# Gated cross-attention with rotary embedding, then a gated feed-forward with scaled weights

A Trainium2 kernel in raw Bass, and a series of changes to it. Each change is traced through the code, then its result is given.

The kernel runs 16 batches of cross-attention, one batch per step of 16 slots, and then a gated feed-forward over groups of four batches. In each slot the tensor engine writes numbered items (projections, transposed score products, output mixes) into the three PSUM banks `st_ps`, and the scalar engine reads each item out with a bias, an Exp or a copy. `ST_NO` gives every item its number; its bank (but for the last mix, which goes to a feed-forward bank) is that number modulo three, `st_full` counts the items written and `st_read` the items read, so both counts are right only if the two queues follow the list's order. A separate bank, `pv_ps`, accumulates probabilities times values and also serves the warm-up and gate products. GpSimd rotates and splits projections, normalises inputs, scales heads and adds residuals, while the vector engine takes statistics and maxima and the SP queue moves data through DRAM, all ordered by semaphores.

## The inputs

The reference program's inputs, by name, type and shape:

~~~text
x: float32 [16, 128, 512]
ctx_2048: float32 [16, 128, 512]
g_xattn: float32 [1]
g_ffn: float32 [1]
L0_xattn_Wq: float32 [128, 128]
L0_xattn_bq: float32 [128]
L0_xattn_Wk: float32 [128, 128]
L0_xattn_bk: float32 [128]
L0_xattn_Wv: float32 [128, 128]
L0_xattn_bv: float32 [128]
L0_xattn_Wo: float32 [128, 128]
L0_xattn_bo: float32 [128]
L0_ffn_gate_up_packed: int32 [2816, 64]
L0_ffn_gate_up_scales: float16 [4, 2816]
L0_ffn_down_packed: int32 [512, 176]
L0_ffn_down_scales: float16 [11, 512]
~~~

## The kernel

This version passes the check below. Parts that the changes do not touch are left out, as marked.

~~~python
from contextlib import ExitStack
import numpy as np
import concourse.bass as bass
from concourse import mybir
ALU = mybir.AluOpType
ACT = mybir.ActivationFunctionType
AXIS_X = mybir.AxisListType.X
F32 = mybir.dt.float32
F32R = mybir.dt.float32r
BF16 = mybir.dt.bfloat16
F16 = mybir.dt.float16
FP8E3 = mybir.dt.float8e3
U32 = mybir.dt.uint32
P = 128
B = 16
T = 512
HEADS = 8
KC = P // HEADS
ROT = KC // 2
KT = T // P
INNER = 1408
IT = INNER // P
GU = 2 * INNER // P
LN_EPS = 1e-5
RMS_EPS = 1e-6
SCORE_SCALE = KC ** -0.5
STACK = 64
MAX_ROWS = 2
DATA_ROWS = 3 * KC
QUAD = 4
QUADS = HEADS // QUAD
PAIRS = HEADS // 2
GROUP = 4
GU_COLS = 2 * INNER
GU_WORDS, DN_WORDS = KT * GU_COLS // 4, IT * T // 4
BIT_STEPS = 3
SCALE_AT, DN_AT, GU_AT = 2, 3, 10
X_GAIN = 2.0 ** 11
SLOTS = 2 * QUADS * KT
SPANS = QUADS * KT
ST_BANKS, S_BANKS = 3, 2
X_TILES, C_TILES, PROBS = 8, 4, 3
MIX_AT, ROT_AT, PASS_AT, V_AT, INVERT_AT = 5, 2, 3, 11, 9
AHEAD_PROJ = 3
IMG_ROWS, K_ROW0 = 102, 49
GROUPS = B // GROUP
FIRST_TURN, TAIL_AT, WARM = 12, 3, 9
BANKS = 4
NT = (B // GROUP) * IT
LAG = 2
H_RING = 3
STATS_AT, EVAC_AT, SQUARE_AT, ROOT_AT, NORM_AT, OUT_AT, TURN_AT = 1, 2, 3, 5, 5, 6, IT - KT
STEP_ROWS = 6
def score_of(slot):
    return slot // KT, slot % KT
def weight_of(slot):
    span, jj = divmod(slot, 2)
    quad, kt = divmod(span, KT)
    return span, quad, kt, jj
def transposed_items():
    items = []
    for n in range(AHEAD_PROJ):
        items += [("rot", n), ("pass", n)]
    items.append(("v", 0))
    for b in range(B):
        for slot in range(SLOTS):
            if slot == V_AT and b + 1 < B:
                items.append(("v", b + 1))
            items += [("weight", b, 2 * slot), ("weight", b, 2 * slot + 1)]
            if slot == ROT_AT and b + AHEAD_PROJ < B:
                items.append(("rot", b + AHEAD_PROJ))
            if slot == PASS_AT and b + AHEAD_PROJ < B:
                items.append(("pass", b + AHEAD_PROJ))
            if slot == MIX_AT and b >= 2:
                items.append(("mix", b - 2))
    items += [("mix", B - 2), ("mix", B - 1)]
    return items
def score_items():
    return [("score", b, slot) for b in range(B) for slot in range(SLOTS)]
ST_NO = {item: n for n, item in enumerate(transposed_items())}
S_NO = {item: n for n, item in enumerate(score_items())}
def feed_forward(nc, ctx, d, keep, tiles):
    sb = lambda name, shape, dt: ctx.enter_context(nc.sbuf_tensor(name, shape, dt))
    sem = lambda name: ctx.enter_context(nc.semaphore(name))
# ... lines 85 to 130 left out
    def store(sp, g):
        for j in range(GROUP):
            sp.wait_ge(y_ok, g * GROUP + j + 1)
            sp.dma_start(d["out"][g * GROUP + j], y_out[g % 2][:, j]).then_inc(stored[g % 2], 16)
# ... lines 135 to 144 left out
    def join(dve, T_):
        dve.wait_ge(up_read, 4 * T_ + 4)
        dve.wait_ge(silu_ok, T_ + 1)
        nc.vector.tensor_tensor(hidden[T_ % 2], up[T_ % 2], silu[T_ % 2], ALU.mult).then_inc(hid_ok, 1)
# ... lines 149 to 184 left out
    def normalise(engine, ops, g, j):
        engine.wait_ge(negated, g + 1)
        engine.wait_ge(inv, g + 1)
        if g:
            engine.wait_ge(turned, g * KT)
        ops.tensor_scalar(xn[:, j, :], xg[g][:, j, :], neg_mean[:, j:j + 1], rstd[:, 1, j:j + 1],
                          ALU.add, ALU.mult).then_inc(normed, 1)
    def input_rest(dve, g, k):
        dve.wait_ge(x_heads, g * KT + k + 1)
        nc.vector.tensor_tensor(x_rest[g % 2][:, k], gu_ps[turn_bank(g, k)], x_head[g % 2][:, k], ALU.subtract).then_inc(x_rests, 1)
    def first_input_head(dve, k):
        dve.wait_ge(turned, k + 1)
        nc.vector.tensor_copy(x_head[0][:, k], gu_ps[turn_bank(0, k)]).then_inc(x_heads, 1)
# ... lines 198 to 251 left out
    def pool_step(pool, T_):
        for n in two:
            pool.wait_ge(gate_read, 4 * T_ + 2 * n + 2)
            if T_:
                pool.wait_ge(gate_ok, T_)
            nc.gpsimd.tensor_tensor(pair[:, n], parts[T_ % 2][:, 2 * n], parts[T_ % 2][:, 2 * n + 1], ALU.add).then_inc(pairs_ok, 1)
        pool.wait_ge(pairs_ok, 2 * T_ + 2)
        if T_ >= 2:
            pool.wait_ge(silu_ok, T_ - 1)
        nc.gpsimd.tensor_tensor(gate[T_ % 2], pair[:, 0], pair[:, 1], ALU.add).then_inc(gate_ok, 1)
        g, t = divmod(T_, IT)
        if g and t == ROOT_AT - 1:
            root(pool, g - 1)
        if g + 1 < groups and t == NORM_AT - 1:
            invert_dev(pool, g + 1)
        if g + 1 < groups and NORM_AT <= t < NORM_AT + 2:
            for j in (2 * (t - NORM_AT), 2 * (t - NORM_AT) + 1):
                normalise(pool, nc.gpsimd, g + 1, j)
# ... lines 270 to 286 left out
    def input_head(act, g, k):
        act.wait_ge(turned, g * KT + k + 1)
        nc.scalar.activation(x_head[g % 2][:, k], gu_ps[turn_bank(g, k)], ACT.Copy).then_inc(x_heads, 1)
# ... lines 290 to 337 left out
    def gate_up(pe, T_, n):
# ... lines 339 to 350 left out
        for moving, first in ((x_head, True), (x_rest, False)):
            last = nc.tensor.matmul(gu_ps[n % BANKS], gu_vals[:, k, col:col + P], moving[g % 2][:, k],
                                    start=first, stop=not first)
        last.then_inc(up_done if is_up else gate_done, 1)
    def project_down(pe, T_):
        g, t = divmod(T_, IT)
        pe.wait_ge(h_heads, T_ + 1)
        pe.wait_ge(h_rests, T_ + 1)
        for j in range(GROUP):
# ... lines 360 to 368 left out
            if t == IT - 1 and j < GROUP - 1:
                last.then_inc(y_done, 1)
        last.then_inc(down, 1)
    return {"xg": xg, "xg_in": xg_in, "gu_ps": gu_ps, "gate_read": gate_read, "stored": stored, "store": store,
            "turn_inputs": turn_inputs, "gate_up": gate_up, "project_down": project_down, "scalar_step": scalar_step,
# ... lines 374 to 376 left out
def attend(nc, d, keep):
    with ExitStack() as ctx:
        sb = lambda name, shape, dt: ctx.enter_context(nc.sbuf_tensor(name, shape, dt))
        ps = lambda name, shape, dt: ctx.enter_context(nc.psum_tensor(name, shape, dt))
        sem = lambda name: ctx.enter_context(nc.semaphore(name))
        two = range(2)
        halves = (slice(0, P // 2), slice(P // 2, P))
        halves_t = (slice(0, T // 2), slice(T // 2, T))
        wq, wk, wv, wo = (sb(n, [P, P], F32) for n in ("wq", "wk", "wv", "wo"))
        bias = sb("qk_bias", [P, 2], F32)
        scale = sb("qk_scale", [P, 1], F32)
        bias_v = sb("bias_v", [P, 1], F32)
        ones_row = sb("ones_row", [1, P], F32)
        cos = sb("cos", [P, T], F32)
        bias_o, gate_bias = sb("bias_o", [P, 1], F32), sb("gate_bias", [P, 1], F32)
        gate_in = sb("gate_in", [1, 2], F32)
        xt_all = sb("xt_all", [P, X_TILES, T], F32)
        xt = [xt_all[:, n] for n in range(X_TILES)]
        xn = sb("xn", [P, T], F32)
        stats, moments, rstd = sb("stats", [P, 6], F32), sb("moments", [P, 2], F32), sb("rstd", [P, 1], F32)
        variance, power = sb("variance", [P, 1], F32), keep["power"]
        neg_mean = sb("neg_mean", [P, 1], F32)
# ... lines 399 to 401 left out
        split_rest = sb("split_rest", [P, 2, T], F32R)
        v_all = sb("v_all", [P, 2, KT, QUAD, QUADS, 2 * KC], F32)
        v_ones = [v_all[:, p] for p in two]
        probs = [sb(f"probs{n}", [P, QUAD, T], F32) for n in range(PROBS)]
        max_rows = [sb(f"max_rows{h}", [P, 1 + MAX_ROWS, 2 * 2 * KT], F32R) for h in two]
        max_lines = [sb(f"max_lines{h}", [P, 32], F32R) for h in two]
        pv_all = sb("pv_all", [P, 2, 2, T], F32)
        pv_sb = [[pv_all[:, h, p] for p in two] for h in two]
        sums = [sb(f"sums{p}", [P, 32], F32) for p in two]
        scale_of = sb("scale_of", [P, T], F32)
        heads_out = sb("heads_out", [P, T], F32)
        attn = sb("attn", [P, T], F32)
        gu_bits, dn_bits = keep["gu_bits"], sb("dn_bits", [P, DN_WORDS], U32)
        magnitude = sb("magnitude", [P, DN_WORDS], U32)
        gu_sc16 = sb("gu_sc16", [P, KT, GU], F16)
        dn_sc16 = [sb(f"dn_sc16_{p}", [P, T], F16) for p in two]
        dn_full = sb("dn_full", [P, T], F32)
        st_ps = [ps(f"st_ps{r}", [P, T], F32) for r in range(ST_BANKS)]
        s_ps = [ps(f"s_ps{r}", [P, 2, T], F32) for r in range(S_BANKS)]
        pv_ps = ps("pv_ps", [P, T], F32)
        gates_in = sem("gates_in")
# ... lines 423 to 467 left out
        max_in = [[sem(f"max_in{p}{h}") for h in two] for p in two]
        pv_done = sem("pv_done")
        pv_out = [sem(f"pv_out{h}") for h in two]
        sums_in = [sem(f"sums_in{h}") for h in two]
        inverses = sem("inverses")
        inverse_out = sem("inverse_out")
        inverse_in = sem("inverse_in")
        merged = [sem(f"merged{p}") for p in two]
        heads_ok = sem("heads_ok")
        x_ok = keep["x_ok"]
        x_stored = keep["x_stored"]
        WEIGHTS, TABLES = 16 * 3, 16 * 2
        PARTS = 16 * 4
        HALF = 16 * 2
        turn = lambda n: n // 2 + 1
        columns = lambda quad: slice(2 * quad, 2 * quad + 2)
        last_weight = lambda b, quad: ST_NO["weight", b, (quad + 1) * 2 * SLOTS // QUADS - 1] + 1
        image, max_dram, inv_dram = keep["image"], keep["max_dram"], keep["inv_dram"]
        with ExitStack() as attention:
            over = lambda name, shape, dt: attention.enter_context(nc.sbuf_tensor(name, shape, dt))
# ... lines 488 to 506 left out
        with nc.Block() as block:
# ... lines 508 to 511 left out
            def load_context(sp, n):
                if n >= C_TILES:
                    sp.wait_ge(st_full, ST_NO["v", n - C_TILES] + 1)
                sp.dma_start(ct[n % C_TILES][:], d["ctx"][n]).then_inc(c_in[n % C_TILES], 16)
            def load_inputs(sp, n):
                load_x(sp, n)
                load_context(sp, n)
# ... lines 519 to 552 left out
            def load_max(sp, n, h):
                sp.wait_ge(max_out[h], 16 * (n + 1))
                for odd in two:
                    row = STACK * odd + DATA_ROWS
                    sp.dma_start(q_stack[n % 2][row:row + MAX_ROWS, columns(h), :].bitcast(F32).rearrange("r j t -> r (j t)"),
                                 max_dram[n, h, :, odd].rearrange("r i e -> r (i e)")).then_inc(max_in[n % 2][h], 16)
            def gather_sums(sp, b, h):
                sp.wait_ge(pv_out[h], b + 1)
                if b >= 2:
                    sp.wait_ge(inverse_out, 16 * QUADS * (b - 1))
                first = KC if h == 0 else 0
                sp.dma_start(sums[b % 2][64 * h:64 * h + 64, :], pv_sb[h][b % 2][first:P:2 * KC, :]).then_inc(sums_in[h], 16)
            def merge_quads(sp, b):
                sp.wait_ge(sums_in[0], 16 * (b + 1))
                for j in range(QUAD):
                    rows = slice(2 * KC * j + KC, 2 * KC * (j + 1))
                    sp.dma_start(pv_sb[0][b % 2][rows, :], pv_sb[1][b % 2][rows, :]).then_inc(merged[b % 2], 16)
            def store_inverse(sp, b):
                sp.wait_ge(inverses, b + 1)
                for h in two:
                    sp.dma_start(inv_dram[b, :, h, :], sums[b % 2][64 * h:64 * h + 64, :]).then_inc(inverse_out, 16)
            def load_inverse(sp, b):
                sp.wait_ge(inverse_out, 16 * QUADS * (b + 1))
                if b:
                    sp.wait_ge(heads_ok, b)
                sp.dma_start(scale_of[:], inv_dram[b].rearrange("j h t -> (j h) t").unsqueeze(1).to_broadcast(
                    [HEADS, KC, T])).then_inc(inverse_in, 16)
            def store_x(sp, b):
                sp.wait_ge(x_ok, b + 1)
                if b >= 2:
                    sp.wait_ge(x_stored[b % 2], turn(b - 2) * 16)
                sp.dma_start(keep["x_dram"][b], xt[b % X_TILES]).then_inc(x_stored[b % 2], 16)
            def load_group(sp, g):
                for stored_p in x_stored:
                    sp.wait_ge(stored_p, 16 * (g + 1) * (GROUP // 2))
                rows = keep["x_dram"][g * GROUP:(g + 1) * GROUP].rearrange("j p t -> p j t")
                sp.dma_start(ffn["xg"][g], rows).then_inc(ffn["xg_in"][g], 16)
            def load_down_scale(sp, t):
                if t >= 2:
                    sp.wait_ge(dn_product, t - 1)
                sp.dma_start(dn_sc16[t % 2][:], d["down_scales"][t].rearrange("(a h) -> a h", a=1).to_broadcast([P, T])).then_inc(dn_sc_in[t % 2], 16)
            def store_projection(sp, n, w):
                store_head(sp, n, w)
                store_rest(sp, n, w)
            def sync_step(sp, b):
                nxt, proj_n = b + 1 < B, b + AHEAD_PROJ
                if not nxt:
                    sp.wait_ge(st_full, last_weight(B - 2, 1))
                    load_group(sp, 0)
                store_max(sp, b, 1)
# ... lines 603 to 647 left out
            def _(sp):
                load_inputs(sp, 0)
                for out, name in ((wq, "wqT"), (wk, "wkT"), (bias, "qk_bias")):
                    sp.dma_start(out[:], d[name]).then_inc(weights_in, 16)
                for out, name in ((cos, "cos"), (sin, "sin")):
                    sp.dma_start(out[:], d[name]).then_inc(table_in, 16)
                load_inputs(sp, 1)
                load_inputs(sp, 2)
                load_inputs(sp, 3)
                store_projection(sp, 0, 0)
                store_rest(sp, 0, 1)
                sp.wait_ge(ones_set, 2)
                for j in range(PAIRS):
                    load_first(sp, j)
                for w in two:
                    store_projection(sp, 1, w)
                store_max(sp, 0, 0)
                load_half(sp, 1, 0)
                load_max(sp, 0, 0)
                for w in two:
                    store_projection(sp, 2, w)
                load_x(sp, 4)
                for b in range(B):
                    sync_step(sp, b)
                gather_sums(sp, B - 1, 1)
                merge_quads(sp, B - 1)
                sp.wait_ge(pv_done, B * SPANS)
                load_group(sp, 1)
                store_inverse(sp, B - 1)
                load_inverse(sp, B - 1)
                for g in range(GROUPS):
                    ffn["store"](sp, g)
                for stored_p in ffn["stored"]:
                    sp.wait_ge(stored_p, 16 * B // 2)
# ... lines 682 to 691 left out
            def project_rot(pe, n):
                out = st_bank(pe, ("rot", n))
                pe.wait_ge(normed, n + 1)
                pe.wait_ge(c_in[n % C_TILES], 16 * (n // C_TILES + 1))
                for rows, w, x in ((halves[0], wq, xn), (halves[1], wk, ct[n % C_TILES])):
                    last = nc.tensor.matmul(out[rows], w[:, halves[0]], x[:], start=True, stop=True)
                last.then_inc(st_full, 1)
            def project_pass(pe, n):
                out = st_bank(pe, ("pass", n))
                for rows, w, x in ((halves[0], wq, xn), (halves[1], wk, ct[n % C_TILES])):
                    last = nc.tensor.matmul(out[rows], w[:, halves[1]], x[:], start=True, stop=True)
                last.then_inc(st_full, 1)
            def project_v(pe, n):
                out = st_bank(pe, ("v", n))
                for k in range(KT):
                    last = nc.tensor.matmul(out[:, k * P:(k + 1) * P], ct[n % C_TILES][:, k * P:(k + 1) * P], wv[:],
                                            start=True, stop=True)
                last.then_inc(st_full, 1)
            def score(pe, n, slot):
                j, qt = score_of(slot)
                p = n % 2
                if n == 0:
                    if qt == 0:
                        pe.wait_ge(first_in[j], HALF)
                elif slot % (SLOTS // QUADS) == 0:
                    pe.wait_ge(half_in[p][j // 2], HALF * ((n + 1) // 2))
                out = s_bank(pe, ("score", n, slot))
                for odd in two:
                    rows = slice(STACK * odd, STACK * odd + DATA_ROWS)
                    last = nc.tensor.matmul(out[:, odd, :], q_stack[p][rows, j, qt * P:(qt + 1) * P], k_stack[p][rows, j, :],
                                            start=True, stop=True)
                last.then_inc(s_full, 1)
            def weigh(pe, b, slot):
                span, quad, kt, jj = weight_of(slot)
                p, j = b % 2, 2 * quad + jj
                if slot % (SLOTS // QUADS) == 0:
                    pe.wait_ge(max_in[p][quad], 16 * 2 * turn(b))
                for odd in two:
                    rows = slice(STACK * odd, STACK * odd + DATA_ROWS + MAX_ROWS)
                    out = st_bank(pe, ("weight", b, 2 * slot + odd))
                    nc.tensor.matmul(out[:], k_stack[p][rows, j, kt * P:(kt + 1) * P], q_stack[p][rows, j, :],
                                     start=True, stop=True).then_inc(st_full, 1)
            def values(pe, b, span, part):
                quad, kt = divmod(span, KT)
                at = b * SPANS + span
                cols = halves_t[part]
                pe.wait_ge(st_read, ST_NO["weight", b, 4 * span + 3] + 1)
                if kt == 0 and part == 0:
                    if quad == 0:
                        pe.wait_ge(st_read, ST_NO["v", b] + 1)
                        if b == 0:
                            pe.wait_ge(consts, 6)
                        if b:
                            pe.wait_ge(pv_out[1], b)
                    else:
                        pe.wait_ge(pv_out[0], b + 1)
                for j in range(QUAD):
                    last = nc.tensor.matmul(pv_ps[2 * KC * j:2 * KC * (j + 1), cols], v_ones[b % 2][:, kt, j, quad, :],
                                            probs[at % PROBS][:, j, cols], start=(kt == 0 and part == 0), stop=(kt == KT - 1 and part == 1))
                if part == 1:
                    last.then_inc(pv_done, 1)
            def mix(pe, b):
                if b < B - 1:
                    out = st_bank(pe, ("mix", b))[:]
                else:
                    pe.wait_ge(ffn["gate_read"], 4 * TAIL_AT + 3)
                    out = ffn["gu_ps"][0]
                pe.wait_ge(heads_ok, b + 1)
                nc.tensor.matmul(out, wo[:], heads_out[:], start=True, stop=True).then_inc(st_full, 1)
            def tensor_step(pe, b):
                for slot in range(SLOTS):
                    if b + 1 < B:
                        score(pe, b + 1, slot)
                        if slot == V_AT:
                            project_v(pe, b + 1)
                    weigh(pe, b, slot)
                    if slot == ROT_AT and b + AHEAD_PROJ < B:
                        project_rot(pe, b + AHEAD_PROJ)
                    if slot == PASS_AT and b + AHEAD_PROJ < B:
                        project_pass(pe, b + AHEAD_PROJ)
                    if slot == MIX_AT and b >= 2:
                        mix(pe, b - 2)
                    if slot >= 3:
                        values(pe, b, (slot - 3) // 2, (slot - 3) % 2)
                    elif slot == 0 and b:
                        values(pe, b - 1, SPANS - 2, 1)
                    elif b:
                        values(pe, b - 1, SPANS - 1, slot - 1)
                    if b == B - 1 and FIRST_TURN <= slot < FIRST_TURN + KT:
                        if slot == FIRST_TURN:
                            pe.wait_ge(s_read, B * SLOTS)
                        ffn["turn_inputs"](pe, 0, slot - FIRST_TURN)
            def tensor_feed(pe, T_):
                g, t = divmod(T_, IT)
                if T_ < NT:
                    for n in range(2 if T_ == 0 else 0, 2 * KT):
                        if T_ == 0 and n == KT:
                            pe.wait_ge(gu_turned, 2 * BIT_STEPS)
                        if T_ == TAIL_AT + 1 and n == 0:
                            pe.wait_ge(st_read, ST_NO["mix", B - 1] + 1)
                        ffn["gate_up"](pe, T_, n)
                if T_ == 0:
# ... lines 794 to 798 left out
                if T_ == LAG:
                    pe.wait_ge(dn_rested, IT)
                    pe.wait_ge(st_read, ST_NO["mix", B - 2] + 1)
                    pe.wait_ge(pv_out[1], B)
                if T_ >= LAG:
                    ffn["project_down"](pe, T_ - LAG)
            @block.tensor
            def _(pe):
                pe.wait_ge(values_set, 1)
                ones = v_ones[0].rearrange("p k j q c -> p (k j q c)")
                for _ in range(WARM):
                    nc.tensor.matmul(pv_ps[:, 0:P], ones[:, 0:P], ones[:, 0:P], start=True, stop=True)
                pe.wait_ge(weights_in, WEIGHTS)
                project_rot(pe, 0)
                project_pass(pe, 0)
                for n in (1, 2):
                    project_rot(pe, n)
                    project_pass(pe, n)
                for slot in range(SLOTS):
                    score(pe, 0, slot)
                    if slot == 3:
                        pe.wait_ge(wv_in, 16)
                        project_v(pe, 0)
                    if slot == 5:
                        pe.wait_ge(wo_in, 16 * 4)
                        nc.tensor.matmul(pv_ps[:, 0:1], wo[:], bias_v[:], start=True, stop=True).then_inc(spread, 1)
                    if slot == 6:
                        pe.wait_ge(gates_in, 32)
                        pe.wait_ge(consts, 5)
                        nc.tensor.matmul(pv_ps[:, 2:4], ones_row[:], gate_in[:], start=True, stop=True).then_inc(spread, 1)
                for b in range(B):
                    tensor_step(pe, b)
                pe.wait_ge(gu_turned, BIT_STEPS)
                for n in two:
                    ffn["gate_up"](pe, 0, n)
                values(pe, B - 1, SPANS - 2, 1)
                for part in two:
                    values(pe, B - 1, SPANS - 1, part)
                for T_ in range(NT + LAG):
                    tensor_feed(pe, T_)
            def bias_half(act, n, w):
                item = ST_NO[("rot", "pass")[w], n]
                act.wait_ge(st_full, item + 1)
                if n >= 2:
                    act.wait_ge(rests[w], n - 1)
                nc.scalar.activation(proj[n % 2][:, w], st_ps[item % ST_BANKS][:], ACT.Identity, bias=bias[:, w:w + 1],
                                     scale=scale[:]).then_inc(st_read, 1)
            def exponential(act, b, tile):
                item = ST_NO["weight", b, tile]
                span, odd = tile // 4, tile % 2
                at = b * SPANS + span
                act.wait_ge(st_full, item + 1)
                if tile % 4 == 0 and at >= PROBS:
                    act.wait_ge(pv_done, at - PROBS + 1)
                nc.scalar.activation(probs[at % PROBS][:, tile % 4, :], st_ps[item % ST_BANKS][:], ACT.Exp).then_inc(st_read, 1)
            def values_out(act, b, h):
                act.wait_ge(pv_done, b * SPANS + (h + 1) * KT)
                if b >= 2:
                    act.wait_ge(heads_ok, b - 1)
                nc.scalar.activation(pv_sb[h][b % 2], pv_ps[:], ACT.Copy).then_inc(pv_out[h], 1)
            def take_v(act, n):
                item = ST_NO["v", n]
                act.wait_ge(st_full, item + 1)
                if n == 0:
                    act.wait_ge(values_set, 2)
                if n >= 2:
                    act.wait_ge(pv_done, (n - 1) * SPANS)
                out = v_ones[n % 2].rearrange("p k j q (a c) -> p (k j) (q a) c", a=2)[:, :, 0:4:3, :]
                nc.scalar.activation(out, st_ps[item % ST_BANKS][:].rearrange("p (x q c) -> p x q c", q=QUADS, c=KC), ACT.Copy).then_inc(st_read, 1)
            def gate(act, b):
                item = ST_NO["mix", b]
                act.wait_ge(st_full, item + 1)
                if b:
                    act.wait_ge(x_ok, b)
                else:
                    act.wait_ge(consts, 6)
                bank = st_ps[item % ST_BANKS][:] if b < B - 1 else ffn["gu_ps"][0]
                nc.scalar.activation(attn[:], bank, ACT.Identity, bias=gate_bias[:],
                                     scale=keep["gates"][:, 0:1]).then_inc(st_read, 1)
            def scalar_step(act, b):
                for slot in range(SLOTS):
                    if slot == 3 and b:
                        values_out(act, b - 1, 1)
                    if slot == 11:
                        values_out(act, b, 0)
                    if slot == V_AT and b + 1 < B:
                        take_v(act, b + 1)
                    for odd in two:
                        exponential(act, b, 2 * slot + odd)
                    if slot == ROT_AT and b + AHEAD_PROJ < B:
                        bias_half(act, b + AHEAD_PROJ, 0)
                    if slot == PASS_AT and b + AHEAD_PROJ < B:
                        bias_half(act, b + AHEAD_PROJ, 1)
                    if slot == MIX_AT and b >= 2:
                        gate(act, b - 2)
            @block.scalar
            def _(act):
                nc.scalar.preload_act_table_set("exp_and_others")
                act.dma_start(wv[:], d["wvT"]).then_inc(wv_in, 16)
                for n, name in enumerate(("g_xattn", "g_ffn")):
                    act.dma_start(gate_in[:, n:n + 1], d[name].rearrange("(a n) -> a n", a=1)).then_inc(gates_in, 16)
                act.wait_ge(consts, 4)
                for n in range(AHEAD_PROJ):
                    if n == 1:
                        store_head(act, 0, 1)
                    bias_half(act, n, 0)
                    bias_half(act, n, 1)
                    if n == 0:
                        for out, name in ((wo, "woT"), (keep["ident"], "ident")):
                            act.dma_start(out[:], d[name]).then_inc(wo_in, 16)
                        for out, name in ((bias_v, "bv"), (bias_o, "bo")):
                            act.dma_start(out[:], d[name].rearrange("(p a) -> p a", a=1)).then_inc(wo_in, 16)
                        act.dma_start(gu_sc16[:], d["gate_up_scales"]).then_inc(scales_in, 16)
                take_v(act, 0)
                act.wait_ge(spread, 2)
                nc.scalar.activation(keep["gates"][:], pv_ps[:, 2:4], ACT.Tanh).then_inc(gated, 1)
                for b in range(B):
                    scalar_step(act, b)
                nc.scalar.preload_act_table_set("silu_and_others")
                values_out(act, B - 1, 1)
                act.wait_ge(scales_ok, 2)
                for T_ in range(NT + 1):
                    ffn["scalar_step"](act, T_)
                    if T_ == 0:
                        gate(act, B - 2)
                    if T_ == TAIL_AT:
                        gate(act, B - 1)
                    if T_ == IT - KT - 1:
                        act.wait_ge(heads_ok, B)
                ffn["last_squares"](act)
            def rotate(engine, ops, n):
                engine.wait_ge(st_read, ST_NO["pass", n] + 1)
                if n:
                    engine.wait_ge(rotated[1], n)
                tile = proj[n % 2]
                ops.tensor_tensor(cross[:], tile[:], sin[:], ALU.mult).then_inc(crossed, 1)
                engine.wait_ge(crossed, n + 1)
                ops.tensor_tensor(tile[:], tile[:], cos[:].unsqueeze(1).to_broadcast([P, 2, T]), ALU.mult).then_inc(cosine, 1)
                engine.wait_ge(cosine, n + 1)
            def split(engine, ops, n, w):
                tile = proj[n % 2][:, w]
                ops.tensor_tensor(tile, tile, cross[:, 1 - w], ALU.add).then_inc(rotated[w], 1)
                engine.wait_ge(rotated[w], n + 1)
                if n:
                    engine.wait_ge(stored[w], PARTS * n)
                ops.tensor_copy(split_head[:, w], tile).then_inc(heads[w], 1)
                engine.wait_ge(heads[w], n + 1)
                ops.tensor_tensor(split_rest[:, w], tile, split_head[:, w].bitcast(F32), ALU.subtract).then_inc(rests[w], 1)
            def inverse_dev(pool, n):
                pool.wait_ge(stat, n * 2 + 2)
                if n:
                    pool.wait_ge(normed, n)
                nc.gpsimd.tensor_scalar(variance[:], moments[:, 1:2], LN_EPS, None, ALU.add).then_inc(guarded, 1)
                pool.wait_ge(guarded, n + 1)
                if n == 0:
                    pool.wait_ge(power_set, 1)
                nc.gpsimd.tensor_tensor(rstd[:], variance[:], power[:, 0:1], ALU.pow).then_inc(dev, 1)
            def normalise(engine, ops, n):
                engine.wait_ge(dev, n + 1)
                engine.wait_ge(negated, n + 1)
                if n:
                    engine.wait_ge(st_full, ST_NO["pass", n - 1] + 1)
                ops.tensor_scalar(xn[:], xt[n % X_TILES], neg_mean[:], rstd[:], ALU.add, ALU.mult).then_inc(normed, 1)
            def scale_heads(engine, ops, b):
                engine.wait_ge(inverse_in, 16 * (b + 1))
                if b:
                    engine.wait_ge(st_full, ST_NO["mix", b - 1] + 1)
                engine.wait_ge(merged[b % 2], 16 * QUAD * turn(b))
                ops.tensor_tensor(heads_out[:], pv_sb[0][b % 2], scale_of[:], ALU.mult).then_inc(heads_ok, 1)
            def residual(engine, ops, b):
                engine.wait_ge(st_read, ST_NO["mix", b] + 1)
                x = xt[b % X_TILES]
                ops.tensor_tensor(x, x, attn[:], ALU.add).then_inc(x_ok, 1)
            def statistics(dve, n):
                dve.wait_ge(x_in[n % X_TILES], 16 * (n // X_TILES + 1))
                if n:
                    dve.wait_ge(normed, n)
                nc.vector.bn_stats(stats[:], xt[n % X_TILES]).then_inc(stat, 1)
                dve.wait_ge(stat, n * 2 + 1)
                nc.vector.bn_aggr(moments[:], stats[:]).then_inc(stat, 1)
                dve.wait_ge(stat, n * 2 + 2)
                nc.vector.tensor_scalar(neg_mean[:], moments[:, 0:1], -1.0, None, ALU.mult).then_inc(negated, 1)
            def rotate_first(dve):
                tile = proj[0]
                dve.wait_ge(st_read, ST_NO["rot", 0] + 1)
                nc.vector.tensor_tensor(cross[:, 0], tile[:, 0], sin[:, 0], ALU.mult).then_inc(crossed_first, 1)
                dve.wait_ge(crossed_first, 1)
                nc.vector.tensor_tensor(tile[:, 0], tile[:, 0], cos[:], ALU.mult).then_inc(cosine_first, 1)
                dve.wait_ge(st_read, ST_NO["pass", 0] + 1)
                nc.vector.tensor_tensor(cross[:, 1], tile[:, 1], sin[:, 1], ALU.mult).then_inc(crossed, 1)
                dve.wait_ge(cosine_first, 1)
                dve.wait_ge(crossed, 1)
                split(dve, nc.vector, 0, 0)
                nc.vector.tensor_tensor(tile[:, 1], tile[:, 1], cos[:], ALU.mult).then_inc(cosine, 1)
                dve.wait_ge(cosine, 1)
                split(dve, nc.vector, 0, 1)
# ... lines 995 to 1000 left out
            def turn_max(dve, n, h):
                dve.wait_ge(s_read, S_NO["score", n, (h + 1) * SLOTS // QUADS - 1] + 1)
                plain = max_rows[h][:].bitcast(F32)
                nc.vector.tensor_reduce(max_rows[h][:, 1], plain[:, 0].rearrange("p (i a) -> p i a", a=1), AXIS_X, ALU.max,
                                        negate=True).then_inc(max_head[h], 1)
                dve.wait_ge(max_head[h], n + 1)
                with nc.allow_low_precision(reason="two addends, rounded once to the row that the product reads"):
# ... lines 1008 to 1046 left out
            def turn_gate_up(dve, piece):
                for step in range(BIT_STEPS):
                    turn_nibbles(dve, gu_bits, step, slice(piece * DN_WORDS, (piece + 1) * DN_WORDS), BIT_STEPS * piece, gu_turned)
            @block.vector
            def _(dve):
                for tile in v_ones:
                    nc.vector.memset(tile, 1.0).then_inc(values_set, 1)
                nc.vector.memset(scale[halves[0], :], SCORE_SCALE).then_inc(consts, 1)
                nc.vector.memset(scale[halves[1], :], 1.0).then_inc(consts, 1)
                statistics(dve, 0)
                dve.wait_ge(weights_in, WEIGHTS)
                dve.wait_ge(consts, 2)
                for column in two:
                    nc.vector.tensor_scalar(bias[:, column:column + 1], bias[:, column:column + 1], scale[:], None,
                                            ALU.mult).then_inc(consts, 1)
                normalise(dve, nc.vector, 0)
                nc.vector.memset(ones_row[:], 1.0).then_inc(consts, 1)
                dve.wait_ge(table_in, TABLES)
                rotate_first(dve)
                for n in (1, 2):
                    statistics(dve, n)
                    normalise(dve, nc.vector, n)
                statistics(dve, 3)
                dve.wait_ge(scales_in, 16)
                nc.vector.tensor_scalar(keep["gu_sc"][:, :, 0:IT], gu_sc16[:, :, 0:IT], 4.0 / X_GAIN, None, ALU.mult).then_inc(scales_ok, 1)
                nc.vector.tensor_scalar(keep["gu_sc"][:, :, IT:GU], gu_sc16[:, :, IT:GU], 16.0 / X_GAIN, None, ALU.mult).then_inc(scales_ok, 1)
                for slot in range(SLOTS):
                    maxima(dve, 0, slot)
                    if slot == 7:
                        turn_max(dve, 0, 0)
                dve.wait_ge(gated, 1)
                nc.vector.scalar_tensor_tensor(gate_bias[:], pv_ps[:, 0:1], bias_o[:], keep["gates"][:, 0:1], ALU.add,
                                               ALU.mult).then_inc(consts, 1)
                for b in range(B - 1):
                    vector_step(dve, b)
                turn_max(dve, B - 1, 1)
                dve.wait_ge(gu_in, 32 * KT)
                turn_gate_up(dve, 0)
                for j in range(GROUP):
                    ffn["statistics"](dve, 0, j)
                invert_sums(dve, B - 2)
                for j in range(GROUP):
                    ffn["normalise"](dve, nc.vector, 0, j)
                turn_gate_up(dve, 1)
                for k in range(KT):
                    ffn["first_input_head"](dve, k)
                    ffn["input_rest"](dve, 0, k)
                dve.wait_ge(scales_ok, 2)
                for T_ in range(NT + 1):
                    ffn["vector_step"](dve, T_)
                    if T_ == 0:
                        invert_sums(dve, B - 1)
                ffn["last_finish"](dve)
            def pool_step(pool, b):
                proj_n = b + AHEAD_PROJ
                if proj_n < B:
                    rotate(pool, nc.gpsimd, proj_n)
                    for w in two:
                        split(pool, nc.gpsimd, proj_n, w)
                if b + 4 < B:
                    inverse_dev(pool, b + 4)
                    normalise(pool, nc.gpsimd, b + 4)
                if b >= 2:
                    residual(pool, nc.gpsimd, b - 2)
                if b:
                    scale_heads(pool, nc.gpsimd, b - 1)
                if DN_AT <= b < DN_AT + IT:
                    scale_down(pool, b - DN_AT)
            def scale_down(pool, t):
# ... lines 1116 to 1119 left out
                vals = dn_bits[:].bitcast(FP8E3)[:, t * T:(t + 1) * T]
                nc.gpsimd.tensor_tensor(dn_full[:], vals, dn_sc16[t % 2][:], ALU.mult).then_inc(dn_product, 1)
                pool.wait_ge(dn_product, t + 1)
                nc.gpsimd.tensor_copy(keep["dn_head"][:, t, :], dn_full[:]).then_inc(dn_headed, 1)
                pool.wait_ge(dn_headed, t + 1)
                nc.gpsimd.tensor_tensor(keep["dn_rest"][:, t, :], dn_full[:], keep["dn_head"][:, t, :].bitcast(F32),
                                        ALU.subtract).then_inc(dn_rested, 1)
            @block.gpsimd
            def _(pool):
                nc.gpsimd.memset(power[:], -0.5).then_inc(power_set, 1)
                for tile in k_stack:
                    nc.gpsimd.memset(tile.bitcast(F32), 1.0).then_inc(ones_set, 1)
                inverse_dev(pool, 0)
                for n in (1, 2):
                    inverse_dev(pool, n)
                pool.wait_ge(table_in, TABLES)
                for n in (1, 2):
                    rotate(pool, nc.gpsimd, n)
                    for w in two:
                        split(pool, nc.gpsimd, n, w)
                inverse_dev(pool, 3)
                normalise(pool, nc.gpsimd, 3)
                for b in range(B - 1):
                    pool_step(pool, b)
                residual(pool, nc.gpsimd, B - 3)
                ffn["invert_dev"](pool, 0)
                scale_heads(pool, nc.gpsimd, B - 2)
                for T_ in range(NT):
                    ffn["pool_step"](pool, T_)
                    if T_ == 0:
                        residual(pool, nc.gpsimd, B - 2)
                    if T_ == TAIL_AT - 1:
                        scale_heads(pool, nc.gpsimd, B - 1)
                    if T_ == TAIL_AT:
                        residual(pool, nc.gpsimd, B - 1)
                for part in two:
                    ffn["last_root"](pool, part)
def build(nc, d):
    with ExitStack() as ctx:
        sb = lambda name, shape, dt: ctx.enter_context(nc.sbuf_tensor(name, shape, dt))
        keep = {
# ... lines 1161 to 1165 left out
            "x_stored": [ctx.enter_context(nc.semaphore(f"x_stored{p}")) for p in range(2)],
            "x_ok": ctx.enter_context(nc.semaphore("x_ok")),
            "gates": sb("gates", [P, 2], F32),
            "power": sb("power", [P, GROUP], F32),
            "image": nc.dram_tensor("image", [B, IMG_ROWS, HEADS, T], F32).ap(),
            "max_dram": nc.dram_tensor("max_scratch", [B, QUADS, MAX_ROWS, 2, 2 * KT, P], F32).ap(),
            "inv_dram": nc.dram_tensor("inverse_scratch", [B, QUAD, QUADS, T], F32).ap(),
            "x_dram": nc.dram_tensor("x_scratch", [X_TILES, P, T], F32).ap(),
        }
        attend(nc, d, keep)
def kernel(**inputs):
# ... lines 1177 to 1206 left out
    d = {name: nc.dram_tensor(name + "_dram", v.shape, mybir.dt.from_np(v.dtype), kind="ExternalInput").ap()
         for name, v in arrays.items()}
    d["out"] = nc.dram_tensor("out_dram", (B, P, T), F32, kind="ExternalOutput").ap()
# ... lines 1210 to 1213 left out
~~~

## The check

Each version is built for the chip and then run in the instruction-level simulator with its race detector on. The run must end, and the outputs must be finite and agree with the reference within bounds. A version can fail by a data race (a PSUM bank conflict among them), a semaphore race, a deadlock, NaN or inf, wrong values, a read of memory that it has not written, or a refusal by the build. The simulator fills memory that was never written with NaN and refuses most reads of bytes that still belong to an earlier tile.

## Change 1, to the kernel above

~~~diff
--- before.py
+++ after.py
@@ -762,9 +762,9 @@
                 for slot in range(SLOTS):
                     if b + 1 < B:
                         score(pe, b + 1, slot)
-                        if slot == V_AT:
-                            project_v(pe, b + 1)
                     weigh(pe, b, slot)
+                    if slot == V_AT and b + 1 < B:
+                        project_v(pe, b + 1)
                     if slot == ROT_AT and b + AHEAD_PROJ < B:
                         project_rot(pe, b + AHEAD_PROJ)
                     if slot == PASS_AT and b + AHEAD_PROJ < B:
~~~

The change makes `tensor_step` issue `project_v` after `weigh` in slot `V_AT`, and leaves `transposed_items` and `scalar_step` as they were. Two things are to be checked: whether the `st_full` count that `take_v` awaits is reached only after `project_v` has written its bank, and whether each `st_bank` wait around that slot still covers the last read of the bank it hands out.

`transposed_items` numbers `("v", 1)` 31 and the two weights of batch 0, slot 11, 32 and 33. `tensor_step` now writes 32, then 33, then 31, and each adds one to `st_full`, which stands at 31 before them. The count becomes 32 with the first weight product, 33 with the second, and 34 only with the last matmul of `project_v`.

`take_v(act, 1)` comes before both `exponential` calls in the scalar engine's slot 11 and awaits `item + 1` = 32. The weight product of item 32 releases it, while the four matmuls of `project_v` into `st_ps[1]` (31 % 3 = 1) are still to be issued. The Copy reads that bank with nothing ordering it after those writes.

At the second place the reads keep the list's order 31, 32, 33, so `st_read` counts 32, 33 and 34 stand for those items. Item 34, the next user of bank 1, is covered by 32, and items 28 to 30 are read before. That side holds; the unordered pair is the write by `project_v` and the read by `take_v`.

Verdict: it fails with a data race.

Result: the version failed with a data race.

~~~text
PsumBankConflict: PSUM bank conflict (core 0): Activation READ(st_ps1) and the earlier PE WRITE(st_ps1) both use PSUM bank 1, partitions 0-31, and nothing orders them: the earlier instruction is PE instruction #147 and engine Activation is only synchronized with PE instructions through #142. Two engines may not access one 2048-byte PSUM bank within the same 32-partition quadrant at the same time, reads included and whether or not their bytes overlap (here partitions 0-127 on PE and 0-127 on Activation): the bank is one single-ported RAM per partition and the hardware does not arbitrate. On trn2 the NEFF runs to completion and NRT reports TRAINIUM_NC_ERROR_TYPE_PSUM_COLLISION (NRT_EXEC_COMPLETED_WITH_ERR, code 1004), a colliding read can return corrupted data and a colliding Activation or DVE write is mostly dropped; measured for every pairing of a PE write, an Activation read or write and a DVE read or write in one block, clean across quadrants and across banks. Order the two with a semaphore wait, or put them on different banks. (neuron-cc's scheduler fences such pairs, in a pass concourse does not run; Tile serializes the accesses to each PSUM bank.)
[cut]
~~~

## Change 2, to the kernel above

~~~diff
--- before.py
+++ after.py
@@ -40,7 +40,7 @@
 SPANS = QUADS * KT
 ST_BANKS, S_BANKS = 3, 2
 X_TILES, C_TILES, PROBS = 8, 4, 3
-MIX_AT, ROT_AT, PASS_AT, V_AT, INVERT_AT = 5, 2, 3, 11, 9
+MIX_AT, ROT_AT, PASS_AT, V_AT, INVERT_AT = 6, 3, 3, 11, 9
 AHEAD_PROJ = 3
 IMG_ROWS, K_ROW0 = 102, 49
 GROUPS = B // GROUP
@@ -64,9 +64,9 @@
     items.append(("v", 0))
     for b in range(B):
         for slot in range(SLOTS):
+            items += [("weight", b, 2 * slot), ("weight", b, 2 * slot + 1)]
             if slot == V_AT and b + 1 < B:
                 items.append(("v", b + 1))
-            items += [("weight", b, 2 * slot), ("weight", b, 2 * slot + 1)]
             if slot == ROT_AT and b + AHEAD_PROJ < B:
                 items.append(("rot", b + AHEAD_PROJ))
             if slot == PASS_AT and b + AHEAD_PROJ < B:
@@ -762,9 +762,9 @@
                 for slot in range(SLOTS):
                     if b + 1 < B:
                         score(pe, b + 1, slot)
-                        if slot == V_AT:
-                            project_v(pe, b + 1)
                     weigh(pe, b, slot)
+                    if slot == V_AT and b + 1 < B:
+                        project_v(pe, b + 1)
                     if slot == ROT_AT and b + AHEAD_PROJ < B:
                         project_rot(pe, b + AHEAD_PROJ)
                     if slot == PASS_AT and b + AHEAD_PROJ < B:
@@ -881,10 +881,10 @@
                         values_out(act, b - 1, 1)
                     if slot == 11:
                         values_out(act, b, 0)
+                    for odd in two:
+                        exponential(act, b, 2 * slot + odd)
                     if slot == V_AT and b + 1 < B:
                         take_v(act, b + 1)
-                    for odd in two:
-                        exponential(act, b, 2 * slot + odd)
                     if slot == ROT_AT and b + AHEAD_PROJ < B:
                         bias_half(act, b + AHEAD_PROJ, 0)
                     if slot == PASS_AT and b + AHEAD_PROJ < B:
~~~

The change moves `MIX_AT` to 6 and `ROT_AT` to 3, and puts the v work behind the weight work of slot `V_AT` in `transposed_items`, `tensor_step` and `scalar_step`. Two things are to be checked: whether all three list every `st_ps` item in one order, and whether the waits in slots 3 and 6 can all be met with three `st_ps` banks and the in-order queues.

Within a slot `transposed_items` appends two weights, then v, rot, pass and mix. `tensor_step` calls `weigh`, `project_v`, `project_rot`, `project_pass`, `mix`; `scalar_step` calls two `exponential`, `take_v`, two `bias_half`, `gate`, under the same slot tests. In batch 0, slot 3 is items 13 to 16 and slot 11 is 31, 32, 33 in all three. So `st_read` 32 means items 0 to 31 are read, and item 34 may take bank 1.

An item needs the read of the item three before it. In slot 3, rot needs slot 2's second weight and pass needs slot 3's first, both already issued. `values_out(act, b - 1, 1)` ahead of them needs `pv_done` 8b, from PE's slot 2. `normed` b + 4 comes from `pool_step(b - 1)`, or before the loop for b = 0.

In slot 6, `mix(pe, b - 2)` needs slot 5's second weight and `heads_ok` b - 1, raised in `pool_step(b - 1)`. `gate` needs `x_ok` b - 2, from `residual` earlier in that pool step. Each of these waits points backwards, so no circle forms.

Verdict: it passes the check.

Result: the version passed the check.

## Change 3, on top of change 2

~~~diff
--- before.py
+++ after.py
@@ -386,7 +386,6 @@
         bias = sb("qk_bias", [P, 2], F32)
         scale = sb("qk_scale", [P, 1], F32)
         bias_v = sb("bias_v", [P, 1], F32)
-        ones_row = sb("ones_row", [1, P], F32)
         cos = sb("cos", [P, T], F32)
         bias_o, gate_bias = sb("bias_o", [P, 1], F32), sb("gate_bias", [P, 1], F32)
         gate_in = sb("gate_in", [1, 2], F32)
@@ -408,8 +407,11 @@
         pv_all = sb("pv_all", [P, 2, 2, T], F32)
         pv_sb = [[pv_all[:, h, p] for p in two] for h in two]
         sums = [sb(f"sums{p}", [P, 32], F32) for p in two]
-        scale_of = sb("scale_of", [P, T], F32)
+        scale_then_rest = sb("scale_then_rest", [P, T], F32R)
+        scale_of, heads_rest = scale_then_rest[:].bitcast(F32), scale_then_rest
         heads_out = sb("heads_out", [P, T], F32)
+        heads_head = sb("heads_head", [P, T], F32R)
+        wo_head, wo_rest = sb("wo_head", [P, P], F32R), sb("wo_rest", [P, P], F32R)
         attn = sb("attn", [P, T], F32)
         gu_bits, dn_bits = keep["gu_bits"], sb("dn_bits", [P, DN_WORDS], U32)
         magnitude = sb("magnitude", [P, DN_WORDS], U32)
@@ -474,6 +476,10 @@
         inverse_in = sem("inverse_in")
         merged = [sem(f"merged{p}") for p in two]
         heads_ok = sem("heads_ok")
+        heads_cut = sem("heads_cut")
+        heads_split = sem("heads_split")
+        wo_cut = sem("wo_cut")
+        wo_split = sem("wo_split")
         x_ok = keep["x_ok"]
         x_stored = keep["x_stored"]
         WEIGHTS, TABLES = 16 * 3, 16 * 2
@@ -740,7 +746,7 @@
                     if quad == 0:
                         pe.wait_ge(st_read, ST_NO["v", b] + 1)
                         if b == 0:
-                            pe.wait_ge(consts, 6)
+                            pe.wait_ge(consts, 5)
                         if b:
                             pe.wait_ge(pv_out[1], b)
                     else:
@@ -756,8 +762,12 @@
                 else:
                     pe.wait_ge(ffn["gate_read"], 4 * TAIL_AT + 3)
                     out = ffn["gu_ps"][0]
-                pe.wait_ge(heads_ok, b + 1)
-                nc.tensor.matmul(out, wo[:], heads_out[:], start=True, stop=True).then_inc(st_full, 1)
+                pe.wait_ge(heads_split, b + 1)
+                if b == 0:
+                    pe.wait_ge(wo_split, 1)
+                for n, (w, h) in enumerate(((wo_head, heads_head), (wo_rest, heads_head), (wo_head, heads_rest))):
+                    last = nc.tensor.matmul(out, w[:], h[:], start=(n == 0), stop=(n == 2))
+                last.then_inc(st_full, 1)
             def tensor_step(pe, b):
                 for slot in range(SLOTS):
                     if b + 1 < B:
@@ -824,8 +834,8 @@
                         nc.tensor.matmul(pv_ps[:, 0:1], wo[:], bias_v[:], start=True, stop=True).then_inc(spread, 1)
                     if slot == 6:
                         pe.wait_ge(gates_in, 32)
-                        pe.wait_ge(consts, 5)
-                        nc.tensor.matmul(pv_ps[:, 2:4], ones_row[:], gate_in[:], start=True, stop=True).then_inc(spread, 1)
+                        pe.wait_ge(values_set, 2)
+                        nc.tensor.matmul(pv_ps[:, 2:4], v_ones[1].rearrange("p k j q c -> p (k j q c)")[0:1, 0:P], gate_in[:], start=True, stop=True).then_inc(spread, 1)
                 for b in range(B):
                     tensor_step(pe, b)
                 pe.wait_ge(gu_turned, BIT_STEPS)
@@ -871,7 +881,7 @@
                 if b:
                     act.wait_ge(x_ok, b)
                 else:
-                    act.wait_ge(consts, 6)
+                    act.wait_ge(consts, 5)
                 bank = st_ps[item % ST_BANKS][:] if b < B - 1 else ffn["gu_ps"][0]
                 nc.scalar.activation(attn[:], bank, ACT.Identity, bias=gate_bias[:],
                                      scale=keep["gates"][:, 0:1]).then_inc(st_read, 1)
@@ -964,7 +974,11 @@
                 if b:
                     engine.wait_ge(st_full, ST_NO["mix", b - 1] + 1)
                 engine.wait_ge(merged[b % 2], 16 * QUAD * turn(b))
-                ops.tensor_tensor(heads_out[:], pv_sb[0][b % 2], scale_of[:], ALU.mult).then_inc(heads_ok, 1)
+                ops.tensor_tensor(heads_out[:], pv_sb[0][b % 2], scale_of, ALU.mult).then_inc(heads_ok, 1)
+                engine.wait_ge(heads_ok, b + 1)
+                ops.tensor_copy(heads_head[:], heads_out[:]).then_inc(heads_cut, 1)
+                engine.wait_ge(heads_cut, b + 1)
+                ops.tensor_tensor(heads_rest[:], heads_out[:], heads_head[:].bitcast(F32), ALU.subtract).then_inc(heads_split, 1)
             def residual(engine, ops, b):
                 engine.wait_ge(st_read, ST_NO["mix", b] + 1)
                 x = xt[b % X_TILES]
@@ -1060,7 +1074,6 @@
                     nc.vector.tensor_scalar(bias[:, column:column + 1], bias[:, column:column + 1], scale[:], None,
                                             ALU.mult).then_inc(consts, 1)
                 normalise(dve, nc.vector, 0)
-                nc.vector.memset(ones_row[:], 1.0).then_inc(consts, 1)
                 dve.wait_ge(table_in, TABLES)
                 rotate_first(dve)
                 for n in (1, 2):
@@ -1139,6 +1152,10 @@
                         split(pool, nc.gpsimd, n, w)
                 inverse_dev(pool, 3)
                 normalise(pool, nc.gpsimd, 3)
+                pool.wait_ge(wo_in, 16 * 4)
+                nc.gpsimd.tensor_copy(wo_head[:], wo[:]).then_inc(wo_cut, 1)
+                pool.wait_ge(wo_cut, 1)
+                nc.gpsimd.tensor_tensor(wo_rest[:], wo[:], wo_head[:].bitcast(F32), ALU.subtract).then_inc(wo_split, 1)
                 for b in range(B - 1):
                     pool_step(pool, b)
                 residual(pool, nc.gpsimd, B - 3)
~~~

The change splits `wo` and `heads_out` into F32R heads and rests for `mix`, stores `heads_rest` over `scale_of`, and replaces `ones_row` by a row of `v_ones[1]`. Two things are to be checked: whether `load_inverse` refills `scale_of` only after `mix` has read the previous `heads_rest`, and whether the row of `v_ones[1]` holds ones when the gate matmul reads it.

`scale_heads` for batch 14 multiplies by `scale_of` and raises `heads_ok` to 15, then copies `heads_head`, then writes `heads_rest` into the same bytes as `scale_of` and raises `heads_split` to 15. `mix(pe, 14)` awaits `heads_split` 15, and its third matmul reads `heads_rest`. In the version it starts from, the multiply was the buffer's last use, so `heads_ok` freed it.

`load_inverse(sp, 15)` still waits only for `inverse_out` and `sp.wait_ge(heads_ok, b)`, 15. That count precedes even the write of `heads_rest`. On the SP queue `sp.wait_ge(pv_done, B * SPANS)` stands before it, but the last `values` call is issued before `tensor_feed`, and the last mix in `tensor_step` is mix 13, so mix 14 comes later. The DMA can overwrite `heads_rest` while PE reads it.

At the second place both `v_ones` tiles are set to 1.0, PE awaits `values_set` 2, and `take_v(act, 1)` awaits `project_v(pe, 1)`, later in the PE queue. The row holds ones. The refill of `scale_of` is what stays unordered.

Verdict: it fails with a data race.

Result: the version failed with a data race.

~~~text
RaceCondition: Single-core race (core 0)
WRITE(scale_then_rest) without proper synchronization with prior op READ(scale_then_rest) which is PE instruction #2264, but this WRITE is only synchronized with PE instructions through #2261. The current op is SDMA packets on HWDGE queue of SP (qSPDynamicHW) engines 0,1,2,3,4,5,6,7 (#500 on engine 0).
Prior Instruction I-4504 :  PE Matmult out=[dt.float32@st_ps1_set:[[512, 128], [1, 512]]] in=[dt.float32r@scale_then_rest_set:[[512, 128], [1, 512]], dt.float32r@wo_head_set:[[128, 128], [1, 128]]] start_tensor_calc=False stop_tensor_calc=True tile_size=(128, 128) tile_position=(0, 0)  update:S[st_full]++1
[cut]
~~~
